# A change to a kernel

A Trainium2 kernel in Tile for eight cores. Each change is traced through the code before it is run; then its result is given, and at the end why.

## The inputs

From the reference program:

~~~python
kernel_name = 'mk_xattn_seq_d1_seqx_r4_582dd6'
~~~

The reference program's inputs, by name, type and shape, before any split over the cores:

~~~text
x: bfloat16 [8, 256, 1024]
ctx_4096: bfloat16 [8, 256, 1024]
L0_xattn_Wq: bfloat16 [1024, 1024]
L0_xattn_Aq: bfloat16 [1024, 16]
L0_xattn_Bq: bfloat16 [16, 1024]
L0_xattn_Wk: bfloat16 [1024, 256]
L0_xattn_Ak: bfloat16 [1024, 16]
L0_xattn_Bk: bfloat16 [16, 256]
L0_xattn_Wv: bfloat16 [1024, 256]
L0_xattn_Av: bfloat16 [1024, 16]
L0_xattn_Bv: bfloat16 [16, 256]
L0_xattn_Wo: bfloat16 [1024, 1024]
L0_xattn_Ao: bfloat16 [1024, 16]
L0_xattn_Bo: bfloat16 [16, 1024]
~~~

## The kernel

This version passes the check below.

~~~python
from concourse import mybir
from concourse.libnrt import CoreAddress, get_dma_mask_from_physical, logical_to_physical_core_id
from concourse.masks import make_identity
F32 = mybir.dt.float32
BF = mybir.dt.bfloat16
ACTF = mybir.ActivationFunctionType
ALU = mybir.AluOpType
AX = mybir.AxisListType
ENG = mybir.EngineType
SCALE = 1.0 / (32.0 ** 0.5)
L = "L0_xattn_"
def input_shard_spec():
    b = ("core_a", "core_b", "hbm")
    return {"x": (b, None, None), "ctx_4096": (b, None, None)}
def kernel(tc, ins, outs):
    nc = tc.nc
    with (
        tc.sbuf_pool(name="const", bufs=1) as cp,
        tc.sbuf_pool(name="work", bufs=2) as wp,
        tc.psum_pool(name="psum", bufs=1) as pp,
        tc.manual_schedule(engines={ENG.PE, ENG.Activation, ENG.DVE, ENG.Pool}),
    ):
        body(tc, nc, ins, outs[0], cp, wp, pp)
def body(tc, nc, ins, out, cp, wp, pp):
    pieces = [(0, 0, 1), (0, 1, 1), (0, 2, 1), (0, 3, 1), (1, 0, 1), (1, 1, 1), (1, 2, 1), (1, 3, 1)]
    every = {p: cp.tile([128, 7, 256 * p[2]], BF, name=f"every{p[0]}{p[1]}") for p in pieces}
    with tc.collective(replica_groups=[list(range(8))], shared_outs=[e[:] for e in every.values()],
                       sems=len(pieces) + 1) as cc:
        compute(tc, nc, ins, out, cp, wp, pp, every, cc)
def compute(tc, nc, ins, out, cp, wp, pp, every, cc):
    x = ins["x"]
    ctx = ins["ctx_4096"]
    P4 = [slice(32 * i, 32 * i + 32) for i in range(4)]
    turn = [0]
    def bank(shape, name, dt=F32, j=None):
        if j is None:
            j = turn[0]
            turn[0] = (j + 1) % 8
        return pp.tile(shape, dt, name=name, tag=f"bank{j}")
    def evac(eng, o, i):
        if eng is nc.scalar:
            eng.copy(out=o, in_=i)
        else:
            eng.tensor_copy(out=o, in_=i)
    ident = cp.tile([128, 128], BF, name="ident")
    ones = cp.tile([128, 128], BF, name="ones")
    akv = cp.tile([128, 8, 32], BF, name="akv")
    aq = cp.tile([128, 8, 32], BF, name="aq")
    ao = cp.tile([128, 8, 32], BF, name="ao")
    b4 = cp.tile([128, 2560], BF, name="b4")
    bq16 = cp.tile([16, 1024], BF, name="bq16")
    sel = cp.tile([16, 8, 16], BF, name="sel")
    bkv_s = cp.tile([128, 512], BF, name="bkv_s")
    half4 = cp.tile([128, 4], F32, name="half4")
    half = cp.tile([128, 2], F32, name="half")
    v1 = cp.tile([128, 2, 8, 33], BF, name="v1")
    nms = [cp.tile([128, 2, 128], BF, name=f"nm{j}") for j in range(2)]
    nc.scalar.preload_act_table_set("exp_and_others")
    nc.vector.memset(ones[:], 1.0)
    make_identity(nc, ident[:])
    nc.vector.memset(aq[:], 0.0)
    spin_src = cp.tile([128, 512], BF, name="spin_src")
    nc.vector.memset(spin_src[:], 1.0)
    junk = bank([128, 512], "junk", j=7)
    for _ in range(24):
        nc.tensor.matmul(junk[:, 0:128], lhsT=ones[:], rhs=ones[:], start=True, stop=True)
    for j in range(2):
        nc.vector.memset(nms[j][:], 0.0)
    nc.vector.memset(ao[:], 0.0)
    nc.vector.tensor_copy(out=sel[:], in_=ident[0:16, 0:16].rearrange("p (o r) -> p o r", o=1).to_broadcast([16, 8, 16]))
    nc.vector.memset(v1[:, :, :, 32:33], 1.0)
    ctx_n = cp.tile([128, 2, 1024], BF, name="ctx_n")
    x_n = cp.tile([128, 2, 1024], BF, name="x_n")
    wk = [cp.tile([128, 4, 256], BF, name=f"wk{h}") for h in range(2)]
    wv = cp.tile([128, 8, 256], BF, name="wv")
    wq = [[cp.tile([128, 4, 512], BF, name=f"wq{g}{h}") for h in range(2)] for g in range(2)]
    wqp = [[cp.tile([128, 4, 4, 128], BF, name=f"wqp{g}{h}") for h in range(2)] for g in range(2)]
    wo = cp.tile([128, 8, 1024], BF, name="wo")
    ak_s = cp.tile([128, 8, 16], BF, name="ak_s")
    av_s = cp.tile([128, 8, 16], BF, name="av_s")
    aq_s = cp.tile([128, 8, 16], BF, name="aq_s")
    ao_s = cp.tile([128, 8, 16], BF, name="ao_s")
    def pk(name):
        return ins[L + name].rearrange("(p k) n -> p k n", k=8)
    wq_v = pk("Wq")
    def load_wq(g):
        for h in range(2):
            nc.sync.dma_start(out=wq[g][h][:], in_=wq_v[:, 4 * h:4 * h + 4, g * 512:(g + 1) * 512])
    def rep8(w):
        return w.rearrange("(o r) n -> o r n", o=1).to_broadcast([8, 16, w.shape[1]])
    nc.scalar.dma_start(out=aq_s[:], in_=pk("Aq"))
    for t in range(2):
        nc.sync.dma_start(out=x_n[:, t, :], in_=x[0, t * 128:(t + 1) * 128, :])
    nc.sync.dma_start(out=bq16[:], in_=ins[L + "Bq"][:, :])
    load_wq(0)
    nc.sync.dma_start(out=ak_s[:], in_=pk("Ak"))
    nc.sync.dma_start(out=av_s[:], in_=pk("Av"))
    for t in range(2):
        nc.sync.dma_start(out=ctx_n[:, t, :], in_=ctx[0, t * 128:(t + 1) * 128, :])
    nc.sync.dma_start(out=bkv_s[:, 0:256], in_=rep8(ins[L + "Bk"]))
    nc.sync.dma_start(out=bkv_s[:, 256:512], in_=rep8(ins[L + "Bv"]))
    for h in range(2):
        nc.sync.dma_start(out=wk[h][:], in_=pk("Wk")[:, 4 * h:4 * h + 4, :])
    nc.sync.dma_start(out=wv[:], in_=pk("Wv"))
    load_wq(1)
    wo_v = ins[L + "Wo"].rearrange("(g i r d) n -> i d g r n", g=2, i=4, r=4)
    for i in range(4):
        for g in range(2):
            nc.sync.dma_start(out=wo[P4[i], 4 * g:4 * g + 4, :], in_=wo_v[i, :, g])
    nc.sync.dma_start(out=b4[:, 1536:2560], in_=rep8(ins[L + "Bo"]))
    nc.gpsimd.memset(half4[:], 1.0)
    nc.gpsimd.affine_select(out=half4[:], in_=half4[:], pattern=[[-32, 4]], base=0, channel_multiplier=1,
                            compare_op=ALU.is_ge, fill=0.0)
    nc.gpsimd.affine_select(out=half4[:], in_=half4[:], pattern=[[32, 4]], base=15, channel_multiplier=-1,
                            compare_op=ALU.is_ge, fill=0.0)
    nc.gpsimd.tensor_copy(out=aq[:, :, 0:16], in_=aq_s[:])
    nc.gpsimd.tensor_copy(out=akv[:, :, 0:16], in_=ak_s[:])
    nc.gpsimd.tensor_copy(out=akv[:, :, 16:32], in_=av_s[:])
    ao_v = ins[L + "Ao"].rearrange("(g i r d) n -> i d g r n", g=2, i=4, r=4)
    for i in range(4):
        for g in range(2):
            nc.gpsimd.dma_start(out=ao_s[P4[i], 4 * g:4 * g + 4, :], in_=ao_v[i, :, g])
    ctxT = cp.tile([128, 8, 256], BF, name="ctxT")
    xT = cp.tile([128, 8, 256], BF, name="xT")
    kT = cp.tile([128, 2, 256], BF, name="kT")
    qTa = cp.tile([128, 2, 2, 128], BF, name="qTa")
    qTb = [[cp.tile([128, 2, 128], BF, name=f"qTb{qc}{u}") for u in range(1, 4)] for qc in range(2)]
    qT = [[qTb[qc][u - 1][:] if u else qTa[:, qc] for u in range(4)] for qc in range(2)]
    cT = [cp.tile([128, 8, 128], BF, name=f"cT{qc}") for qc in range(2)]
    outb = {p: cp.tile([128, 256 * p[2]], BF, name=f"outb{p[0]}{p[1]}") for p in every}
    def transpose_in(src, dst, engs, js=(None, None)):
        v = src.rearrange("p (h k) -> p k h", k=8)
        for h in range(2):
            ps = bank([128, 4, 128], "tps", BF, js[h])
            for k in range(4):
                nc.tensor.transpose(ps[:, k, :], v[:, 4 * h + k, :], ident[:])
            evac(engs[h], dst[:, 4 * h:4 * h + 4, :], ps[:])
    def lora_mm(a, src, n, c0, c1, ps, j):
        if ps is None:
            ps = bank([128, n], "aps", j=j)
        for k in range(c0, c1):
            nc.tensor.matmul(ps[P4[k % 4], :], lhsT=a[:, k, :], rhs=src[:, k, :], start=(k < 4), stop=(k >= 4))
        return ps
    def lora_ev(ps, n, name, eng):
        t = cp.tile([128, n], BF, name=name)
        if eng is nc.scalar:
            eng.mul(out=t[:], in_=ps[:], mul=2.0)
        else:
            eng.tensor_scalar_mul(t[:], ps[:], 2.0)
        return t
    def lora_a(a, src, n, name, eng, j=None):
        return lora_ev(lora_mm(a, src, n, 0, 8, None, j), n, name, eng)
    def permute_wq(g, h, eng, k0=0, k1=4):
        evac(eng, wqp[g][h][:, k0:k1].rearrange("p k r (i d) -> p k r i d", i=4),
             wq[g][h][:, k0:k1].rearrange("p k (i r d) -> p k r i d", i=4, r=4))
    def bq_rep(g, j):
        ps = bank([128, 512], "bqps", j=j)
        nc.tensor.matmul(ps[:], lhsT=sel[:].rearrange("k a b -> k (a b)"), rhs=bq16[:, g * 512:(g + 1) * 512],
                         start=True, stop=True)
        return ps
    def bq_ev(g, ps, eng):
        evac(eng, b4[:, 512 + g * 512:1024 + g * 512].rearrange("p (r i d) -> p r i d", r=4, i=4),
             ps[:].rearrange("p (i r d) -> p r i d", i=4, r=4))
    def q_half(ps, r, h):
        for k in range(4):
            nc.tensor.matmul(ps[:], lhsT=wqp[0][h][:, k, r, :], rhs=xT[:, 4 * h + k, 0:ps.shape[1]],
                             start=(h == 0 and k == 0), stop=False)
        if h:
            b0 = 512 + r * 128
            nc.tensor.matmul(ps[:], lhsT=b4[:, b0:b0 + 128], rhs=tq[:, 0:ps.shape[1]], start=False, stop=True)
    def Q(qc, u, j, eng, ps=None, two=None):
        g = u // 2
        qs = slice(qc * 128, qc * 128 + 128)
        if ps is None and two is None:
            ps = bank([128, 2, 128], "qps", j=j)[:]
        def part(o, jj, h):
            r = 2 * (u % 2) + jj
            for k in range(4 * h, 4 * h + 4):
                nc.tensor.matmul(o, lhsT=wqp[g][h][:, k % 4, r, :], rhs=xT[:, k, qs], start=(k == 0), stop=False)
            if h:
                b0 = 512 + g * 512 + r * 128
                nc.tensor.matmul(o, lhsT=b4[:, b0:b0 + 128], rhs=tq[:, qs], start=False, stop=True)
        if two is not None:
            os = [bank([128, 128], "qps", j=j) for j in two]
            for h in range(2):
                for jj in range(2):
                    part(os[jj][:], jj, h)
            for jj in range(2):
                evac(eng, qT[qc][u][:, jj, :], os[jj][:])
            return
        for jj in range(2):
            for h in range(2):
                part(ps[:, jj, :], jj, h)
        evac(eng, qT[qc][u], ps)
    def k_mm(ps, g, h):
        for k in range(4):
            nc.tensor.matmul(ps[:], lhsT=wk[h][:, k, g * 128:(g + 1) * 128], rhs=ctxT[:, 4 * h + k, :],
                             start=(h == 0 and k == 0), stop=False)
    def k_end(ps, g, eng):
        nc.tensor.matmul(ps[:], lhsT=b4[:, g * 128:(g + 1) * 128], rhs=tkv[:], start=False, stop=True)
        evac(eng, kT[:, g, :], ps[:])
    def V_mm(o, t, g):
        ts = slice(t * 128, (t + 1) * 128)
        for k in range(8):
            nc.tensor.matmul(o, lhsT=ctxT[:, k, ts], rhs=wv[:, k, g * 128:(g + 1) * 128], start=(k == 0), stop=False)
        nc.tensor.matmul(o, lhsT=tkv[:, ts], rhs=b4[:, 256 + g * 128:384 + g * 128], start=False, stop=True)
    def V_ev(o, t0, t1, g, eng):
        evac(eng, v1[:, t0:t1, 4 * g:4 * g + 4, 0:32], o)
    units = [(qc, u) for qc in range(2) for u in range(4)]
    st = {}
    def S(n, X):
        qc, u = units[n]
        pss = [bank([128, 2, 256], "sps", j=j) for j in X]
        for r in range(2):
            for i in range(4):
                nc.tensor.matmul(pss[i][:, r, :], lhsT=qT[qc][u][P4[i], r, :], rhs=kT[P4[i], u // 2, :],
                                 start=True, stop=True)
        st["s", n] = pss
    def smax(n, i):
        nc.vector.tensor_reduce(out=nms[n % 2][:, :, 32 * i], in_=st["s", n][i][:], op=ALU.max, axis=AX.X,
                                negate=True)
    def M(n, j):
        ps = bank([128, 2, 128], "mps", BF, j)
        for r in range(2):
            nc.tensor.transpose(ps[:, r, :], nms[n % 2][:, r, :], ident[:])
        mT = wp.tile([128, 2, 128], BF, name="mT", tag="mT")
        nc.scalar.copy(out=mT[:], in_=ps[:])
        st["mT", n] = mT
    def C(c, j, eng, ps=None):
        if ps is None:
            ps = bank([128, 2, 128], "cps", BF, j)
        qc, u = units[c]
        for r in range(2):
            nc.tensor.transpose(ps[:, r, :], st["o", c][:, r], ident[:])
        st["c", c] = ps
        if eng is not None:
            C_ev(c, eng)
    def C_ev(c, eng):
        qc, u = units[c]
        evac(eng, cT[qc][:, 2 * u:2 * u + 2, :], st["c", c][:])
    def T(n, X):
        qc, u = units[n]
        g = u // 2
        mT = st["mT", n]
        pss = [bank([128, 2, 2, 128], "stps", j=j) for j in X]
        for t in range(2):
            for i in range(4):
                nc.tensor.matmul(pss[i][:, t], lhsT=kT[P4[i], g, t * 128:(t + 1) * 128], rhs=qT[qc][u][P4[i], :, :],
                                 start=True, stop=False)
            for i in range(4):
                nc.tensor.matmul(pss[i][:, t], lhsT=ones[32 * i:32 * i + 1, :], rhs=mT[32 * i:32 * i + 1],
                                 start=False, stop=True)
        st["t", n] = pss
        st["pt", n] = [wp.tile([128, 2, 2, 128], BF, name=f"pt{i}") for i in range(4)]
    def exps(n, i):
        nc.scalar.activation(st["pt", n][i][:], st["t", n][i][:], ACTF.Exp, scale=SCALE)
    def PV(n, j, ps=None):
        g = units[n][1] // 2
        pts = st["pt", n]
        if ps is None:
            ps = bank([128, 2, 4, 33], "pvps", j=j)
        for i in range(4):
            for r in range(2):
                for t in range(2):
                    nc.tensor.matmul(ps[:, r, i, :], lhsT=pts[i][:, t, r, :], rhs=v1[:, t, 4 * g + i, :],
                                     start=(t == 0), stop=(t == 1))
        st["pv", n] = ps
    def norm(n, c=None, cj=None):
        ps = st["pv", n]
        rl = wp.tile([128, 8, 1], F32, name="rl", tag="rl")
        nc.vector.reciprocal(out=rl[:], in_=ps[:].rearrange("p r i d -> p (r i) d")[:, :, 32:33])
        if c is not None:
            C(c, cj, nc.vector)
        o = wp.tile([128, 2, 128], BF, name="o", tag="o")
        nc.vector.tensor_tensor(out=o[:].rearrange("p r (i d) -> p (r i) d", d=32),
                                in0=ps[:].rearrange("p r i d -> p (r i) d")[:, :, 0:32],
                                in1=rl[:].to_broadcast([128, 8, 32]), op=ALU.mult)
        st["o", n] = o
    def out_mm(qc, m, c0, c1, j=None):
        if c0 == 0:
            st["out", qc, m] = bank([128, 256], "ops", j=j)
        for c in range(c0, c1):
            nc.tensor.matmul(st["out", qc, m][:], lhsT=cT[qc][:, c, :], rhs=wo[:, c, m * 256:(m + 1) * 256],
                             start=(c == 0), stop=False)
    def out_res(qc, m):
        nc.tensor.matmul(st["out", qc, m][:], lhsT=ident[:], rhs=x_n[:, qc, m * 256:(m + 1) * 256],
                         start=False, stop=False)
    def out_end(qc, m):
        nc.tensor.matmul(st["out", qc, m][:], lhsT=to[qc][:], rhs=b4[:, 1536 + m * 256:1792 + m * 256],
                         start=False, stop=True)
    def out_ev(qc, m, eng):
        p = [p for p in every if p[0] == qc and p[1] <= m < p[1] + p[2]][0]
        o = outb[p][:, (m - p[1]) * 256:(m - p[1] + 1) * 256]
        ps = st["out", qc, m]
        if eng is nc.scalar:
            eng.copy(out=o, in_=ps[:])
        else:
            eng.tensor_tensor(out=o, in0=ps[:], in1=x_n[:, qc, m * 256:(m + 1) * 256], op=ALU.add)
    total = 0
    for r in range(1, 8):
        a = logical_to_physical_core_id(r, 0)
        total += bin(get_dma_mask_from_physical(a, logical_to_physical_core_id(0, 0))).count("1")
    def send(p):
        dst, src, sem = every[p], outb[p], cc.sems[list(every).index(p)]
        first = p == list(every)[0]
        ov = out[:, p[0] * 128:(p[0] + 1) * 128, p[1] * 256:(p[1] + p[2]) * 256].rearrange("b p f -> p b f")
        for arm in tc.SwitchCoreId([ENG.Pool, ENG.SP], n=256):
            rank = arm.logical % 8
            if rank == 0:
                if first:
                    cc.wait_entry_barrier(synchronizes=[dst[:]])
                cc.wait_inc(sem, total, acquire=[dst[:]])
                nc.gpsimd.dma_start(out=ov[:, 0, :], in_=src[:])
                nc.sync.dma_start(out=ov[:, 1:8, :], in_=dst[:])
            else:
                root = logical_to_physical_core_id(arm.logical - rank, arm.node_id_4)
                ca = CoreAddress.from_physical(root)
                mask = get_dma_mask_from_physical(int(arm) % 128, root)
                cc.remote_dma(dst[:, rank - 1, :], src[:], remote_sem=sem, pid=ca.pnc,
                              routing_id=ca.rid, dma_engine_mask=mask, local_sem=cc.sems[-1])
                if p == list(every)[-1]:
                    cc.wait_inc(cc.sems[-1], bin(mask).count("1") * len(every),
                                acquire_for_writing=[o[:] for o in outb.values()])
    to = {}
    V_, A_ = nc.vector, nc.scalar
    warm = bank([128, 512], "warm", j=7)
    def spin(n):
        for _ in range(n):
            nc.tensor.matmul(warm[:], lhsT=ones[:], rhs=spin_src[:], start=True, stop=True)
    for t in range(2):
        transpose_in(x_n[:, t, :], xT[:, :, t * 128:(t + 1) * 128], (V_, A_), (2 * t, 2 * t + 1))
    permute_wq(0, 0, V_)
    bps = [bq_rep(g, 5 + g) for g in range(2)]
    tq = lora_a(aq, xT, 256, "tq", A_, 4)
    bq_ev(0, bps[0], A_)
    qps = [bank([128, 256 if r < 2 else 128], "qps", j=r) for r in range(4)]
    for r in range(4):
        q_half(qps[r], r, 0)
    permute_wq(0, 1, V_)
    spin(1)
    bq_ev(1, bps[1], V_)
    V_.tensor_reduce(out=half[:, 0:1], in_=half4[:], op=ALU.add, axis=AX.X)
    V_.tensor_scalar(out=half[:, 1:2], in0=half[:, 0:1], scalar1=-1.0, scalar2=1.0, op0=ALU.mult, op1=ALU.add)
    def q_done(r):
        q_half(qps[r], r, 1)
        if r < 2:
            A_.copy(out=qTa[:, :, r, :], in_=qps[r][:].rearrange("p (c q) -> p c q", c=2))
        else:
            A_.copy(out=qTb[0][0][:, r - 2, :], in_=qps[r][:])
    q_done(0)
    for t in range(2):
        transpose_in(ctx_n[:, t, :], ctxT[:, :, t * 128:(t + 1) * 128], (V_, A_), (4 + 2 * t, 5 + 2 * t))
    q_done(1)
    for w in range(2):
        V_.tensor_scalar(out=b4[:, w * 256:(w + 1) * 256], in0=bkv_s[:, w * 256:(w + 1) * 256],
                         scalar1=half[:, w:w + 1], scalar2=None, op0=ALU.mult)
    tkv = lora_a(akv, ctxT, 256, "tkv", A_, 4)
    kps = bank([128, 256], "kps", j=5)
    k_mm(kps, 0, 0)
    k_mm(kps, 0, 1)
    k_end(kps, 0, A_)
    q_done(2)
    q_done(3)
    def K(g, j, eng):
        ps = bank([128, 256], "kps", j=j)
        for h in range(2):
            k_mm(ps, g, h)
        k_end(ps, g, eng)
    X, t4 = [0, 1, 2, 3], [4, 5, 6, 7]
    S(0, X)
    for i in range(4):
        smax(0, i)
    permute_wq(1, 0, nc.gpsimd, 0, 3)
    for k in range(4):
        permute_wq(1, 1, nc.gpsimd, k, k + 1)
    nc.gpsimd.tensor_copy(out=ao[:, :, 0:16], in_=ao_s[:])
    K(1, t4[0], A_)
    permute_wq(1, 0, A_, 3, 4)
    vps = bank([128, 2, 4, 32], "vps", j=t4[1])
    for g in range(2):
        V_mm(vps[:, g].rearrange("p h d -> p (h d)"), 0, g)
    A_.copy(out=v1[:, 0, :, 0:32].rearrange("p (g h) d -> p g h d", g=2), in_=vps[:])
    M(0, X[3])
    S(1, t4)
    X, t4 = t4, X
    def steady(n):
        T(n, t4)
        for i in range(3):
            exps(n, i)
        for i in range(3):
            smax(n + 1, i)
        exps(n, 3)
        if n < 2:
            both = bank([128, 512], "both", j=X[0])
            V_mm(both[:, 256:384], 1, n)
            Q(0, 2 + n, None, A_, both[:, 0:256].rearrange("p (j q) -> p j q", j=2))
            V_ev(both[:, 256:384].rearrange("p (o h d) -> p o h d", o=1, h=4), 1, 2, n, A_)
        else:
            Q(1, n - 1, X[0], A_)
        smax(n + 1, 3)
        if n > 0:
            PV(n - 1, X[2])
            norm(n - 1, n - 2 if n > 1 else None, X[1])
        M(n + 1, X[3])
        S(n + 2, t4)
    for n in range(5):
        steady(n)
        X, t4 = t4, X
    T(5, t4)
    for i in range(3):
        exps(5, i)
    smax(6, 0)
    both = bank([128, 512], "both", j=X[0])
    C(3, None, None, both[:, 0:128].bitcast(BF).rearrange("p (r q) -> p r q", r=2))
    PV(4, None, both[:, 128:392].rearrange("p (r i d) -> p r i d", r=2, i=4))
    smax(6, 1)
    C_ev(3, V_)
    out_mm(0, 0, 0, 6, X[1])
    smax(6, 2)
    la = lora_mm(ao, cT[0], 128, 0, 8, None, X[2])
    out_mm(0, 0, 6, 8)
    to[0] = lora_ev(la, 128, "to0", A_)
    exps(5, 3)
    smax(6, 3)
    norm(4)
    out_end(0, 0)
    M(6, X[3])
    S(7, t4)
    out_ev(0, 0, V_)
    send((0, 0, 1))
    X, t4 = t4, X
    T(6, t4)
    for i in range(4):
        exps(6, i)
    for i in range(4):
        smax(7, i)
    out_mm(0, 1, 0, 8, X[0])
    out_end(0, 1)
    PV(5, t4[0])
    C(4, t4[1], None)
    M(7, X[3])
    out_ev(0, 1, V_)
    send((0, 1, 1))
    norm(5)
    C_ev(4, V_)
    X, t4 = t4, X
    T(7, t4)
    for i in range(4):
        exps(7, i)
    PV(6, X[2])
    C(5, X[1], V_)
    norm(6)
    out_mm(0, 2, 0, 8, X[3])
    out_end(0, 2)
    out_ev(0, 2, V_)
    send((0, 2, 1))
    C(6, X[1], V_)
    la = lora_mm(ao, cT[1], 128, 0, 4, None, X[0])
    PV(7, X[2])
    norm(7)
    out_mm(0, 3, 0, 6, X[3])
    C(7, X[1], V_)
    out_mm(0, 3, 6, 8)
    out_end(0, 3)
    out_ev(0, 3, V_)
    send((0, 3, 1))
    lora_mm(ao, cT[1], 128, 4, 8, la, None)
    to[1] = lora_ev(la, 128, "to1", A_)
    for m in range(4):
        out_mm(1, m, 0, 8, t4[m])
        out_end(1, m)
        out_ev(1, m, V_)
        send((1, m, 1))
~~~

## The check

Each version is built for the chip and then run in the instruction-level simulator with its race detector on. The run must end, and the outputs must be finite and agree with the reference within bounds. A version can fail by a data race, a semaphore race, a deadlock, NaN or inf, wrong values, a read of memory that it has not written, or a refusal by the build. The simulator fills memory that was never written with NaN and refuses most reads of bytes that still belong to an earlier tile. Tile gives a tile its slot at its first write; tiles of one tag take their slots in the order in which the code first writes them, while other ready work may be reordered; a deadlock over slots is found when the kernel is built. The race detector takes semaphore waits and drains, with what follows from them, as order. Queue order serves between TensorE's matmuls and transposes, except in the row-tile case below; on another engine it does not order a compute instruction's write after an earlier compute instruction's read, whatever the distance. It also counts as data races, when nothing orders them, two engines on one PSUM bank and 32-partition quadrant, reads included; two matmuls from different row tiles of one tiling mode into one bank and quadrant; and two Pool instructions in which different Q7 cores both read or both write the same 16 partitions, the cores being counted from each operand's start partition. A wait on an engine's compute instruction covers its earlier compute instructions. Most reads of SBUF or PSUM bytes last written under another tensor's name are refused, padding included.

## Change 1, to the kernel above

~~~diff
--- before.py
+++ after.py
@@ -439,6 +439,7 @@
     PV(5, t4[0])
     C(4, t4[1], None)
     M(7, X[3])
+    out_mm(0, 2, 0, 2, t4[2])
     out_ev(0, 1, V_)
     send((0, 1, 1))
     norm(5)
@@ -447,10 +448,10 @@
     T(7, t4)
     for i in range(4):
         exps(7, i)
-    PV(6, X[2])
+    PV(6, X[3])
     C(5, X[1], V_)
     norm(6)
-    out_mm(0, 2, 0, 8, X[3])
+    out_mm(0, 2, 2, 8)
     out_end(0, 2)
     out_ev(0, 2, V_)
     send((0, 2, 1))
~~~

### Trace

1. The diff, hunk by hunk.
 - Hunk 1 adds `out_mm(0, 2, 0, 2, t4[2])` after `M(7, X[3])`. It creates a [128, 256] F32 tile in tag `bank{t4[2]}`, reads `cT[0]` chunks 0-1 and `wo`, and issues 2 TensorE matmuls.
 - Hunk 2 moves `PV(6, X[2])` to `X[3]`, and replaces `out_mm(0, 2, 0, 8, X[3])` with `out_mm(0, 2, 2, 8)`, which takes no bank.
 - No semaphore, pool or operand shape changes.

2. Bank numbers. X starts as [0,1,2,3] and t4 as [4,5,6,7]. There is one swap after `S(1, t4)` and one after each of five `steady` calls, six in all, so `T(5, t4)` writes banks 4-7 and X is 0-3. `S(7, t4)` writes 4-7. The next swap gives X = 4-7 and t4 = 0-3, so `T(6, t4)` writes 0-3. In that phase out(0,1) has bank 4, `PV(5, t4[0])` bank 0, `C(4, t4[1])` bank 1 and `M(7, X[3])` bank 7. The new call therefore takes bank 2. After the following swap X = 0-3 and t4 = 4-7: PV(6) moves from bank 2 to bank 3, and out(0,2) moves from bank 3 to bank 2.

3. Is bank 2 free at the new call? Its history is `la` (X[2] = 2, read by `lora_ev` for to0), then T(6)[2], read by `exps(6, 2)` on ScalarE. Each tag has one slot, so the first new matmul waits for that read. The exps stand earlier in the code and need T(6) and a `pt2` buffer. With two buffers, pt2 of unit 6 needs unit 4's released, and PV(4) is already issued. Nothing there depends on the new matmul, so no cycle forms. The row-tile writes of T(6)[2] are ordered too, because the read that follows them is waited for.

4. Are the operands ready? `cT[0][:, 0:2]` comes from `C_ev(0)`. All eight chunks of `cT[0]` were already consumed by `out_mm(0, 0, 6, 8)` and the first `la`, after `C_ev(3, V_)`. `wo` was already used by out(0,0). Both reads are of written bytes.

5. Does the split group stay intact? Trip c=0 has `start=(c == 0)` and overwrites; c=1 accumulates. The second call has c0 = 2, skips `if c0 == 0`, and reuses `st["out", 0, 2]`. Trips c=2, 5 and 7 accumulate, then `out_end(0, 2)` adds the LoRA term and stops. Between the halves TensorE writes T(7) in 4-7, PV(6) in 3 and C(5) in 1. The Trainium skill's PSUM page says a first-flag matmul clears bits only in its own 2 KiB bank on the quadrants it writes; bank 2 is untouched by these. The sum covers chunks 0-7 once each.

6. Does `T(7, t4)` find its banks free while the group is open? Bank 4 waits for `out_ev(0, 1, V_)`, banks 5-6 for smax(7), and bank 7 for the M(7) copy. The DVE read of out(0,1) needs only earlier TensorE work, so the open bank 2 blocks none of them.

7. PV(6) in bank 3: the previous tile is T(6)[3], read by `exps(6, 3)`. PV(6) reads `pts[3]`, the output of that same exp, so it follows that exp in any case. The tile holds 264 F32, 1056 bytes, within one bank. Its readers are the reciprocal and multiply of `norm(6)` on DVE.

8. Later tenants. `PV(7, X[2])` takes bank 2 and must wait for `out_ev(0, 2, V_)`, the last reader of out(0,2). That read needs `out_end(0, 2)`, earlier on TensorE than PV(7), so the wait is met. `out_mm(0, 3, 0, 6, X[3])` takes bank 3 and waits for norm(6), whose DVE work precedes `out_ev(0, 2)`; norm(6) needs PV(6), already issued. `C(6, X[1])` and `la` in bank 0 keep their old banks. The final outputs use 4-7.

9. Could two engines meet in bank 2 or 3? Bank 2 goes ScalarE read, TensorE writes, DVE read, TensorE write. Bank 3 goes ScalarE read, TensorE write, DVE reads, TensorE write. Each handover is a tile change or a data dependency, so a wait stands at each one.

10. Weighing. No fault emerged. The riskiest access is the early `start=True` write to bank 2, closed by the slot wait on `exps(6, 2)`; the next is PV(7) over out(0,2), closed by the wait on `out_ev(0, 2, V_)`. The forecast is that the version runs to the end with correct values.

Verdict before the run: it passes the check (chance of passing: 95 in 100).

### Result

The version passed the check.

## Why change 1 passed

A near version deadlocked:

~~~text
concourse.bass_interp.DeadlockException: Deadlock detected!
Tile pvps_1791 (needed by I-1792, InstMatmult from kernel.py::265) is waiting for a slot of tag 'bank2' of pool 'psum' (bufs=1); all of that tag's slots are held by ops_1433.
If the tiles on a line above must be live at the same time, raise bufs= for their tag or give some of them another tag.
Core 0, ins I-1793, InstMatmult from kernel.py::265 deadlocked waiting for instruction I-1792, InstMatmult from kernel.py::265 to start in instruction I-1793
Core 0, ins I-1794, InstMatmult from kernel.py::265 deadlocked waiting for instruction I-1793, InstMatmult from kernel.py::265 to start in instruction I-1794
[cut]
~~~

From that version to this one:

~~~diff
--- before.py
+++ after.py
@@ -449,5 +449,5 @@
     for i in range(4):
         exps(7, i)
-    PV(6, X[2])
+    PV(6, X[3])
     C(5, X[1], V_)
     norm(6)
~~~

The riskiest point is a group left open in a one-slot bank. `out_mm(0, 2, 0, 2, t4[2])` takes bank 2, since t4 is 0-3 there. Its tile is last read by `out_ev(0, 2, V_)`, which needs `out_mm(0, 2, 2, 8)` and `out_end(0, 2)`. Any new bank 2 tile whose TensorE write stands between the two halves would wait for matmuls queued behind it.

After the swap X is 0-3, so `PV(6, X[3])` writes bank 3 instead. That bank was last used by T(6)[3], whose reader `exps(6, 3)` stands earlier and depends on nothing in the open group. T(7) uses banks 4-7 and C(5) bank 1, so nothing before the second half needs bank 2.

The near version had `PV(6, X[2])`, which is bank 2. Its message says `pvps_1791` waits for a slot of `bank2`, `bufs=1`, held by `ops_1433`. The only ops tile the code puts in bank 2 is out(0,2). The rule comes from the message and the one-slot pool: a slot stays held until its tile's last access, and TensorE, listed in `manual_schedule`, keeps the code's order.

The open sum also survives: by the skill's PSUM page a first-flag matmul clears only its own bank.

The trace in hindsight. The forecast was right. Steps 2 and 5-8 decided it: PV(6) in bank 3, T(7) in 4-7, C(5) in 1, and PV(7) in bank 2 only after `out_ev(0, 2, V_)`. Step 7 is partly false: "PV(6) reads `pts[3]`, the output of that same exp, so it follows that exp in any case". PV(6) has 16 matmuls, four per i; the first four read `pts[0]` and only the last four read `pts[3]`. What holds the first write to bank 3 is the slot release after `exps(6, 3)`; the conclusion stands. The trace did not spell out that PV(6) in bank 2 would close a cycle. The pass settles slot order and values in the simulator; the chip is not run.

To carry over. When an accumulation group is split around other TensorE work in a pool with one slot per bank tag, list every bank first written between the halves and check that none is the group's own.
